# A change to a kernel

A Trainium2 kernel in raw Bass. Each change is traced through the code before it is run; then its result is given, and at the end why.

## The inputs

The reference program's inputs, by name, type and shape:

~~~text
x: float32 [64, 32, 512]
itok_B_0_15: int32 [64]
itok_Bx16_0_63: int32 [64, 16]
itok_B_207_1644: int32 [64]
itok_B_0_7: int32 [64]
L0_cond_weights: float32 [16, 32, 32]
L0_ffn_qweight: int32 [64, 512]
L0_ffn_qzeros: int32 [4, 64]
L0_ffn_scales: float16 [4, 512]
L0_ffn_bias: float16 [512]
L1_cond_Wq: float32 [4096, 512]
L1_cond_Wk: float32 [1024, 512]
L1_cond_Wv: float32 [1024, 512]
L1_cond_Wo: float32 [512, 4096]
L1_cond_q_norm_w: float32 [128]
L1_cond_k_norm_w: float32 [128]
L1_cond_k_cache: float32 [64, 32, 8, 128]
L1_cond_v_cache: float32 [64, 32, 8, 128]
L1_ffn_W_up: float32 [512, 512]
L1_ffn_gate_w: float32 [4, 512]
L1_ffn_expert_bias: float32 [4]
L1_ffn_lora_A: float32 [4, 8, 512]
L1_ffn_lora_B: float32 [4, 512, 8]
L2_cond_W: float32 [512, 512]
L2_cond_lora_A: float32 [16, 512, 16]
L2_cond_lora_B: float32 [16, 16, 512]
L2_ffn_w1q: float32 [1376, 128]
L2_ffn_a1: float32 [2, 512]
L2_ffn_b1: float32 [1376, 2]
L2_ffn_w3q: float32 [1376, 128]
L2_ffn_a3: float32 [2, 512]
L2_ffn_b3: float32 [1376, 2]
L2_ffn_w2q: float32 [512, 344]
L2_ffn_a2: float32 [2, 1376]
L2_ffn_b2: float32 [512, 2]
L3_cond_W: float32 [512, 512]
L3_cond_Wr: float32 [8, 512]
L3_cond_A: float32 [8, 16, 512]
L3_cond_B: float32 [8, 512, 16]
L3_ffn_qweight_t: int8 [512, 512]
L3_ffn_wscale: float32 [512]
L3_ffn_bias: float32 [512]
~~~

## The kernel

This version passes the check below. Parts that the changes do not touch are left out, as marked.

~~~python
from contextlib import ExitStack
import numpy as np
import concourse.bass as bass
from concourse import mybir
F32 = mybir.dt.float32
BF16 = mybir.dt.bfloat16
F16 = mybir.dt.float16
I32 = mybir.dt.int32
U32 = mybir.dt.uint32
ALU = mybir.AluOpType
ACT = mybir.ActivationFunctionType
AX = mybir.AxisListType
P = 128
B, S, HID = 64, 32, 512
KC = HID // P
GB = P // S
GROUPS = B // GB
D = 128
HQ, HK = 32, 8
REP = HQ // HK
HALVES = 2
HKH, HQH = HK // HALVES, HQ // HALVES
HT = HQH + HKH
PAGES, PSIZE, NPP = 64, 32, 16
L = NPP * PSIZE
# ... lines 26 to 32 stand in the diff
EPS = 1e-6
NEG = -1e30
def attention(nc, sb, pb, sem, wqkv, wo, dma_wqkv, dma_wo, x1T_d, tab_d, y_d, A, ident, iota, seqf, v_rows, load_beside):
    k_sb = sb("k_sb", [P, 2, NPP + 1, HKH, PSIZE], F32)
    v_sb = sb("v_sb", [P, 2, LC, HKH * D], F32)
    bt = sb("bt", [1, B * NPP], I32)
    v_row = sb("v_row", [P, GB, LC], U32)
    xT = sb("xT", [P, KC, P], F32)
# ... lines 41 to 78 stand in the diff
    projected, raw_copied, squared, summed = (sem(n) for n in ("projected", "raw_copied", "squared", "summed"))
    rstd_step, rope_step, half_made = sem("rstd_step"), sem("rope_step"), sem("half_made")
    q_turned, q_copied = sem("q_turned"), sem("q_copied")
    scored, masked, mask_made, exped = sem("scored"), sem("masked"), sem("mask_made"), sem("exped")
# ... lines 83 to 133 stand in the diff
            def load_w(half):
                for t in range(NT):
                    at = slice(512 * t, 512 * t + 512)
                    e.dma_start(wqkv[:, :, at], A["wqkv_w"][half][:, :, at]).then_inc(dma_wqkv[1][t], 16)
            def load_x(g):
                e.dma_start(xT[:, :, :], x1T_d[bass.ds(g, 1), :, :, :].rearrange("a p k n -> (a p) k n")).then_inc(dma_x, 16)
                e.dma_start(tab[:, :, :], tab_d[bass.ds(g, 1), :, :, :].rearrange("a p k n -> (a p) k n")).then_inc(dma_tab, 16)
            def load_rows(r):
                if not first(r):
                    for i in range(2):
                        e.wait_ge(dma_v[i], 16 * LC * 2 * r)
                e.tensor_copy(v_row[:, :, :], v_rows[:, bass.ds(r * (GB * LC), GB * LC)].rearrange("p (b c) -> p b c", b=GB)).then_inc(rows_ready, 1)
                e.wait_ge(rows_ready, r + 1)
            def load_v(r, b):
                wait(e, weighed, UNITS * r + HKH * (b - 1))
                e.sem_inc(passed, 1)
                for c in range(LC):
# ... lines 151 to 162 stand in the diff
                e.wait_ge(rstd_step, 4 * r + 2 * i + 1)
                e.tensor_tensor(rstd[:, h0:h1], ss[:, h0:h1], mhalf[:, h0:h1], ALU.pow).then_inc(rstd_step, 1)
                e.wait_ge(rstd_step, 4 * r + 2 * i + 2)
                e.wait_ge(raw_copied, NT * r + tiles)
                e.tensor_tensor(raw[:, h0:h1, :], raw[:, h0:h1, :], rstd[:, h0:h1].unsqueeze(2).broadcast_to([P, n, D]), ALU.mult).then_inc(rope_step, 1)
                done = done + 1
                e.wait_ge(rope_step, done)
                if i == 0:
                    e.wait_ge(dma_tab, 16 * (r + 1))
                    wait(e, q_turned, NQT * r)
                for a, m, t in parts[i]:
                    e.tensor_tensor(rot[:, a:a + m, :], raw[:, a:a + m, :], tab[:, t, :].unsqueeze(1).broadcast_to([P, m, D]), ALU.mult).then_inc(rope_step, 1)
                done = done + len(parts[i])
                for half, (to, of) in enumerate(((0, H2), (H2, 0))):
                    if half:
                        if gathers is not None:
                            gathers()
                        e.wait_ge(rope_step, done)
                    for a, m, t in parts[i]:
                        e.tensor_tensor(tmp[:, a - h0:a - h0 + m, :], raw[:, a:a + m, of:of + H2],
                                        tab[:, t + 1, to:to + H2].unsqueeze(1).broadcast_to([P, m, H2]), ALU.mult).then_inc(rope_step, 1)
                    done = done + len(parts[i])
                    e.wait_ge(rope_step, done)
                    e.tensor_tensor(rot[:, h0:h1, to:to + H2], rot[:, h0:h1, to:to + H2], tmp[:, 0:n, :], ALU.add).then_inc(rope_step, 1)
                    done = done + 1
                e.wait_ge(rope_step, done)
            def body(r, xg=None, weights=False):
                if last(r):
                    load_v(r, 2)
# ... lines 192 to 206 stand in the diff
            e.memset(mhalf[:, :], -0.5).then_inc(half_made, 1)
            e.wait_ge(half_made, 1)
            load_rows(0)
            load_v(0, 0)
            load_v(0, 1)
            e.dma_start(wo[:, :, :], A["wo_w"][0]).then_inc(dma_wo[0], 16)
            rotate(0, 0)
            rotate(0, 1)
            e.wait_ge(raw_copied, NT)
            load_x(1)
            body(0, 2)
            with e.Fori(1, GROUPS - 2) as r:
# ... lines 219 to 227 stand in the diff
            body(ROUNDS - 1)
            e.wait_ge(dma_k[1], 16 * NPP * 2 * ROUNDS)
# ... lines 230 to 415 stand in the diff
            def sums(r, t):
# ... lines 417 to 478 stand in the diff
C1, C2 = 6.28125, 0.0019350051879882812
C3 = 2 * PI - C1 - C2
COND_C, STATES = 32, 16
NIB = 8
XB = 4
FOLD = [("w2", (KC, HID)), ("w2t", (KC, HID)), ("b2", (2, HID)), ("b2t", (KC, 2 * P)), ("a13", (KC, 96)), ("w2f", (KC, P + 96)), ("b2f", (2, P + 96))]
FOLDED = P + 96
def embed(nc, sb, pb, sem, wqkv, wo, dma_wqkv, A, x1_d, x1T_d, tab_d, ident, seqf, v_rows):
    fold = inside(wo, FOLD)
    ps_wt = pb("ps_wt", [P, KC, P], F32)
    ps_bt = pb("ps_bt", [P, 2, P], F32)
    dma_fold, folded_v, turned_down, folded_a, out_fold = (sem(n) for n in ("a_dma_fold", "a_folded_v", "a_turned_down", "a_folded_a", "a_out_fold"))
    qw = sb("qw", [P, KC, HID], I32)
    sh = sb("sh", [P, 1], I32)
    qz = sb("qz", [P, KC, HID // NIB], I32)
    zz = sb("zz", [P, KC, HID], I32)
    diff = sb("diff", [P, KC, HID], F16)
    sc = sb("sc", [P, KC, HID], F16)
    wd = sb("wd", [P, KC, HID], F16)
    bias = sb("bias", [P, HID], F16)
    cond = sb("cond", [P, GROUPS], I32)
    row = sb("mix_row", [P, GROUPS], U32)
    packed = sb("packed", [P, GROUPS, S], F32)
# ... lines 502 to 505 left out
    invf = sb("invf", [P, D // 2], F32)
    w4 = sb("w4", [P, 4, D], F32)
    ang = sb("ang", [P, GROUPS, D // 2], F32)
    kk = sb("kk", [P, GROUPS, D // 2], F32)
    aa = sb("aa", [P, GROUPS, D // 2], F32)
    sn = sb("sn", [P, GROUPS, D // 2], F32)
    cs = sb("cs", [P, GROUPS, D // 2], F32)
    tabs = sb("tabs", [P, GROUPS, 4, D], F32)
    btx = sb("btx", [P, HALVES, B * LC], I32)
# ... lines 515 to 522 left out
    ps_y = [pb(f"ps_y{i}", [P, KC, P], F32) for i in range(2)]
    ps_f = [pb(f"ps_f{i}", [P, HID], F32) for i in range(2)]
    ps_x = [pb(f"ps_x{i}", [P, KC, P], F32) for i in range(2)]
# ... lines 526 to 534 left out
    def groups(e, body, between=None):
        for g in range(XB):
            body(g, g, 0, g % 2, g // 2)
        if between is not None:
            between()
        with e.Fori(1, GROUPS // XB - 1) as k:
# ... lines 541 to 546 left out
    def wait(e, s, n):
        if not isinstance(n, int) or n > 0:
            e.wait_ge(s, n)
    with nc.Block() as block:
        @block.sync
        def _(e):
# ... lines 553 to 555 left out
            def load(g, q):
                e.dma_start(xa[:, q, :], A["x_w"][bass.ds(g, 1), :, :].rearrange("a p n -> (a p) n")).then_inc(dma_x[q], 16)
            for to, of in ((sh, "shifts"), (qw, "qweight_w"), (qz, "qzeros_w"), (sc, "scales_w"), (bias, "bias0_w")):
                e.dma_start(to[:], A[of]).then_inc(dma_q, 16)
            for g in range(XB - 1):
                load(g, g)
            def store_xT(g, i):
                e.wait_ge(x1T_copied, g + 1)
                e.dma_start(x1T_d[bass.ds(g, 1), :, :, :].rearrange("a p k n -> (a p) k n"), x1T[:, i, :, :]).then_inc(out_xT[i], 16)
            def body(g, q, kq, i, k):
                if not (isinstance(g, int) and g + XB > GROUPS):
                    wait(e, x1_ready, g)
                    load(g + XB - 1, (q + XB - 1) % XB)
                e.wait_ge(x1_ready, g + 1)
                e.dma_start(x1_d[bass.ds(g, 1), :, :].rearrange("a p n -> (a p) n"), x1[:, i, :]).then_inc(out_x[i], 16)
                if not is_first(g):
                    store_xT(g - 1, 1 - i)
                if isinstance(g, int) and g == 1:
                    for name in ("w2", "w2t", "b2", "b2t", "a13"):
                        e.dma_start(fold[name], A["c_" + name]).then_inc(dma_fold, 16)
                if isinstance(g, int) and g == GROUPS - XB:
                    e.wait_ge(folded_v, 2)
                    e.wait_ge(folded_a, 2)
                    e.dma_start(A["c_w2f"], fold["w2f"]).then_inc(out_fold, 16)
                    e.dma_start(A["b2f"].rearrange("(c a) r n -> (a r) c n", c=2), fold["b2f"]).then_inc(out_fold, 16)
                for t in [t for t, n in enumerate(WEIGHTS_AT) if isinstance(g, int) and n == g]:
                    at = slice(512 * t, 512 * t + 512)
                    e.dma_start(wqkv[:, :, at], A["wqkv_w"][0][:, :, at]).then_inc(dma_wqkv[t], 16)
# ... lines 584 to 590 left out
        def _(e):
            e.memset(bd[:], 0.0).then_inc(bd_zero, 1)
            e.wait_ge(row_ready, 1)
            for g in range(GROUPS):
                e.indirect_dma_start(out=packed[:, g, :], out_offset=None, in_=A["cond_w"],
                                     in_offset=bass.IndirectOffsetOnAxis(ap=row[:, g:g + 1], axis=0)).then_inc(dma_mix, 16)
            done = [0]
            def step(ins):
                done[0] += 1
                ins.then_inc(chain_p, 1)
                e.wait_ge(chain_p, done[0])
# ... lines 602 to 604 left out
            step(e.tensor_scalar(posf[:], posf[:], offs[:, 0:1], None, ALU.add))
            HD = D // 2
            step(e.tensor_tensor(ang[:], posf[:].unsqueeze(2).broadcast_to([P, GROUPS, HD]), invf[:].unsqueeze(1).broadcast_to([P, GROUPS, HD]), ALU.mult))
            step(e.tensor_scalar(kk[:], ang[:], 1.0 / (2 * PI), MAGIC, ALU.mult, ALU.add))
            step(e.tensor_scalar(kk[:], kk[:], -MAGIC, None, ALU.add))
            for c in (C1, C2, C3):
                step(e.tensor_scalar(aa[:], kk[:], -c, None, ALU.mult))
                step(e.tensor_tensor(ang[:], ang[:], aa[:], ALU.add))
            step(e.tensor_scalar(ang[:], ang[:], 3.1415925, -3.1415925, ALU.min, ALU.max))
            e.sem_inc(ang_ready, 1)
            for h in range(HALVES):
                step(e.tensor_scalar(v_rows[:, h * B * LC:(h + 1) * B * LC], btx[:, h, :], float(PSIZE * HALVES), voff[:, h:h + 1], ALU.mult, ALU.add))
            step(e.tensor_copy(seqf[:], seqi[:]))
            e.wait_ge(trig, 2)
            step(e.tensor_tensor(cs[:], cs[:], cs[:], ALU.mult))
            step(e.tensor_scalar(cs[:], cs[:], -2.0, 1.0, ALU.mult, ALU.add))
            step(e.tensor_scalar(aa[:], sn[:], -1.0, None, ALU.mult))
            for s in (0, 2):
                for h in range(2):
                    at = slice(h * HD, h * HD + HD)
                    e.tensor_tensor(tabs[:, :, s, at], cs[:], w4[:, s, at].unsqueeze(1).broadcast_to([P, GROUPS, HD]), ALU.mult).then_inc(tab_ready, 1)
                    e.tensor_tensor(tabs[:, :, s + 1, at], (aa if h == 0 else sn)[:], w4[:, s + 1, at].unsqueeze(1).broadcast_to([P, GROUPS, HD]), ALU.mult).then_inc(tab_ready, 1)
# ... lines 627 to 630 left out
        def _(e):
            e.wait_ge(bd_ready, GB)
            def mix(g, q, kq, i):
                e.wait_ge(dma_x[q], 16 * (kq + 1))
                wait(e, mix_copied, g - 1)
# ... lines 636 to 638 left out
            def ffn(g, i):
                e.wait_ge(mix_copied, g + 1)
                wait(e, half_ready, g - 1)
# ... lines 642 to 644 left out
            def turn(g, i):
                e.wait_ge(x1_ready, g + 1)
                wait(e, x1T_copied, g - 1)
# ... lines 648 to 652 left out
            def body(g, q, kq, i, k):
                if not is_last(g):
                    mix(g + 1, (q + 1) % XB, kq + 1 if q == XB - 1 else kq, 1 - i)
                ffn(g, i)
                if not is_first(g):
                    turn(g - 1, 1 - i)
# ... lines 659 to 671 left out
        def _(e):
            for to, of in ((posi, "seq_tok"), (invf, "inv_freq"), (w4, "rope_w"), (btx, "bt_rows"), (voff, "row_off"), (seqi, "seq_all")):
                e.dma_start(to[:], A[of]).then_inc(dma_t, 16)
            def mix_copy(g, i):
                e.wait_ge(mixed, g + 1)
                wait(e, ffn_done, g - 1)
                e.activation(yT[:, i, :, :], ps_y[i][:, :, :], ACT.Copy).then_inc(mix_copied, 1)
            def turn_copy(g, i, k):
                e.wait_ge(x1_turned, g + 1)
                wait(e, out_xT[i], 16 * k)
                e.activation(x1T[:, i, :, :], ps_x[i][:, :, :], ACT.Copy).then_inc(x1T_copied, 1)
            mix_copy(0, 0)
            def body(g, q, kq, i, k):
                if not is_last(g):
                    mix_copy(g + 1, 1 - i)
                if not is_first(g):
                    turn_copy(g - 1, 1 - i, k - 1 if i == 0 else k)
            def sines():
                e.wait_ge(ang_ready, 1)
                e.activation(sn[:], ang[:], ACT.Sin).then_inc(trig, 1)
                e.activation(cs[:], ang[:], ACT.Sin, scale=0.5).then_inc(trig, 1)
                e.wait_ge(turned_down, 1)
                e.activation(fold["w2f"][:, :, P:FOLDED], ps_wt[:, :, 0:96], ACT.Copy).then_inc(folded_a, 1)
                e.wait_ge(turned_down, 2)
                e.activation(fold["b2f"][:, :, P:FOLDED], ps_bt[:, :, 0:96], ACT.Copy).then_inc(folded_a, 1)
# ... lines 697 to 699 left out
        def _(e):
            done = [0]
            def step(ins):
                done[0] += 1
                ins.then_inc(chain_v, 1)
                e.wait_ge(chain_v, done[0])
            e.wait_ge(dma_c, 32)
            e.tensor_scalar(row[:, :], cond[:, :], float(COND_C), offs[:, 0:1], ALU.mult, ALU.add).then_inc(row_ready, 1)
# ... lines 708 to 714 left out
            e.tensor_tensor(wd[:], diff[:], sc[:], ALU.mult).then_inc(deq, 1)
# ... lines 716 to 720 left out
            def body(g, q, kq, i, k):
                e.wait_ge(ffn_done, g + 1)
                e.tensor_copy(f16[:, i, :], ps_f[i][:, :]).then_inc(half_ready, 1)
                e.wait_ge(half_ready, g + 1)
                e.tensor_tensor(s16[:, i, :], f16[:, i, :], bias[:], ALU.add).then_inc(sum_ready, 1)
                e.wait_ge(sum_ready, g + 1)
                wait(e, out_x[i], 16 * k)
                wait(e, x1_turned, g - 1)
                e.tensor_tensor(x1[:, i, :], xa[:, q, :], s16[:, i, :], ALU.add).then_inc(x1_ready, 1)
# ... lines 730 to 744 left out
BF = mybir.dt.bfloat16
# ... lines 746 to 759 left out
def tail(nc, sb, pb, sem, there, wo, dma_beside, A, x1_d, y_d, out_d, ident):
    w = {}
    loads = []
    after = inside(wo, AFTER)
# ... lines 764 to 803 left out
    xT = two("xT", [P, KC, P])
# ... lines 805 to 824 left out
    qf, qb, qT = two("qf", [P, HID]), two("qb", [P, HID], BF), two("qT", [P, KC, P], BF)
    bank = [[pb(f"c_ps{p}{i}", [P, 512], F32) for i in range(4)] for p in range(2)]
# ... lines 827 to 834 left out
    setup, passed, padded = sem("c_setup"), sem("c_passed"), sem("c_padded")
# ... lines 836 to 844 left out
    with nc.Block() as block:
# ... lines 846 to 867 left out
            def body(k):
                for p in range(2):
                    if not (isinstance(k, int) and k == I_STEPS - 1):
                        e.wait_ge(event["c_done"], 2 * k + p + 1)
                        load(k + 1, p)
                for p in range(2):
                    e.wait_ge(event["out_ready"], 2 * k + p + 1)
                    e.dma_start(out_d[bass.ds(2 * k + p, 1), :, :].rearrange("a p n -> (a p) n"), outb[p][:, :]).then_inc(stored[p], 16)
# ... lines 876 to 1036 left out
        def _(e):
# ... lines 1038 to 1046 left out
            done = [0]
# ... lines 1048 to 1168 left out
def program(nc, A, out):
# ... lines 1170 to 1172 left out
    y_d = nc.dram_tensor("y_scratch", (ROUNDS, P, HID), F32, kind="Internal").ap()
# ... lines 1174 to 1176 left out
    def tools(ctx):
        return (lambda n, s, d: ctx.enter_context(nc.sbuf_tensor(n, s, d)),
                lambda n, s, d: ctx.enter_context(nc.psum_tensor(n, s, d)))
    with ExitStack() as whole:
        sem = lambda n: whole.enter_context(nc.semaphore(n))
        sb, _ = tools(whole)
        ident = sb("ident_sb", [P, P], F32)
        iota = sb("iota_sb", [P, KEYS], F32)
        seqf = sb("seqf", [P, HALVES * B], F32)
# ... lines 1186 to 1193 left out
        with ExitStack() as both:
            sb, _ = tools(both)
            wqkv = sb("wqkv", [P, KC, (HQH + 2 * HKH) * D], F32)
            wo = sb("wo", [P, HQH, HID], F32)
# ... lines 1198 to 1202 left out
            with ExitStack() as ctx:
                sb, pb = tools(ctx)
                embed(nc, sb, pb, sem, wqkv, wo, dma_wqkv[0], A, x1_d, x1T_d, tab_d, ident, seqf, v_rows)
            with ExitStack() as ctx:
                sb, pb = tools(ctx)
                attention(nc, sb, pb, sem, wqkv, wo, dma_wqkv, dma_wo, x1T_d, tab_d, y_d, A, ident, iota, seqf, v_rows, load_beside)
            with ExitStack() as ctx:
                sb, pb = tools(ctx)
# ... lines 1211 to 1293 left out
~~~

## The check

Each version is built for the chip and then run in the instruction-level simulator with its race detector on. The run must end, and the outputs must be finite and agree with the reference within bounds. A version can fail by a data race, a semaphore race, a deadlock, NaN or inf, wrong values, a read of memory that it has not written, or a refusal by the build. The simulator fills memory that was never written with NaN and refuses most reads of bytes that still belong to an earlier tile. The race detector takes semaphore waits and drains, with what follows from them, as order. Queue order serves between TensorE's matmuls and transposes, except in the row-tile case below; on another engine it does not order a compute instruction's write after an earlier compute instruction's read, whatever the distance. It also counts as data races, when nothing orders them, two engines on one PSUM bank and 32-partition quadrant, reads included; two matmuls from different row tiles of one tiling mode into one bank and quadrant; and two Pool instructions in which different Q7 cores both read or both write the same 16 partitions, the cores being counted from each operand's start partition. A wait on an engine's compute instruction covers its earlier compute instructions. Most reads of SBUF or PSUM bytes last written under another tensor's name are refused, padding included.

## Change 1, to the kernel above

~~~diff
--- before.py
+++ after.py
@@ -26,7 +26,7 @@
 LC = L // P
 KEYS = L + S
 PAGES1 = NPP + 1 - P // PSIZE
-KEYS1, KEYS2 = PAGES1 * PSIZE, P
+KEYS1 = PAGES1 * PSIZE
 ROUNDS = HALVES * GROUPS
 UNITS = GB * HKH
 SCALE = 1.0 / float(np.sqrt(D))
@@ -41,38 +41,34 @@
     tab = sb("tab", [P, 4, D], F32)
     raw = sb("raw", [P, HT, D], F32)
     v_raw = sb("v_raw", [P, HKH * D], F32)
-    sq = sb("sq", [P, 2, 512], F32)
     ss = sb("ss", [P, HT], F32)
     rstd = sb("rstd", [P, HT], F32)
     mhalf = sb("mhalf", [P, HT], F32)
     rot = sb("rot", [P, HT, D], F32)
     tmp = sb("tmp", [P, 3 * HT // 5, D // 2], F32)
-    qT = sb("qT", [P, HKH, GB, REP, S], F32)
+    qT = sb("qT", [P, 2, HKH, GB, REP, S], F32)
     kT_new = sb("kT_new", [P, HKH, P], F32)
     v_new = sb("v_new", [P, GB, HKH * D], F32)
-    mask = sb("mask", [P, GB, KEYS], BF16)
-    s_new = sb("s_new", [P, 2, HKH, KEYS2], F32)
-    nmax_new = sb("nmax_new", [P, 2], F32)
-    s_sb = sb("s_sb", [P, 2, KEYS], F32)
+    mask = sb("mask", [P, 2, KEYS], BF16)
     nmax = sb("nmax", [P, 2], F32)
     rsum = sb("rsum", [P, 2], F32)
     rinv = sb("rinv", [P, 2], F32)
-    p_total = sb("p_total", [P, 2], F32)
     p_sb = sb("p_sb", [P, 2, KEYS], F32)
     pT = sb("pT", [P, 2, LC, P], F32)
     pT_new = sb("pT_new", [P, 2, P], F32)
-    oT = sb("oT", [P, HQH, P], F32)
+    oT = sb("oT", [P, 2, HQH, P], F32)
     y_sb = sb("y_sb", [P, HID], F32)
-    ps_s = [pb(f"ps_s{i}", [P, L], F32) for i in range(2)]
-    ps_new = pb("ps_new", [P, 512], F32)
+    FROM, TURNED = 512 - KEYS1, 768
+    ps_s = [pb(f"ps_s{i}", [P, 1024], F32) for i in range(2)]
     ps_pT = pb("ps_pT", [P, LC * P], F32)
-    ps_pTn = pb("ps_pTn", [P, 512], F32)
-    ps_oT = pb("ps_oT", [P, P], F32)
+    ps_oT = pb("ps_oT", [P, 512], F32)
     ps_t = [pb(f"ps_t{i}", [P, 512], F32) for i in range(2)]
-    ps_q = [ps_new, ps_s[0], ps_s[1], ps_pT, ps_pTn]
+    scores = lambda u: ps_s[u % 2][:, FROM:FROM + KEYS]
+    turned_new = lambda u: ps_s[u % 2][:, TURNED:TURNED + P]
+    o_part = lambda u: ps_oT[:, (u % 2) * P:(u % 2) * P + P]
     dma_x, dma_tab, dma_bt = (sem(n) for n in ("dma_x", "dma_tab", "dma_bt"))
-    dma_vn, v_cleared = sem("dma_vn"), sem("v_cleared")
-    new_scored, new_copied, new_ready, placed, rows_ready = (sem(n) for n in ("new_scored", "new_copied", "new_ready", "placed", "rows_ready"))
+    dma_vn = [sem(f"dma_vn{b}") for b in range(GB)]
+    v_cleared, placed, rows_ready = (sem(n) for n in ("v_cleared", "placed", "rows_ready"))
     dma_k = [sem(f"dma_k{i}") for i in range(2)]
     dma_v = [sem(f"dma_v{i}") for i in range(2)]
     dma_y = sem("dma_y")
@@ -83,51 +79,79 @@
     p_turned, p_copied_a, p_copied_v = sem("p_turned"), sem("p_copied_a"), sem("p_copied_v")
     weighed, inverted, normed, o_copied = (sem(n) for n in ("weighed", "inverted", "normed", "o_copied"))
     wo_done, y_copied = sem("wo_done"), sem("y_copied")
+    passed = sem("passed")
     NT = (HQH + 2 * HKH) * D // 512
     NQT = HT * D // 512
-    TILE_AT = [0, 1, 2, 4, 7, 14]
-    EARLY = 1
+    STEPS, STEPS1 = 15, 6
+    TURN_AT = {8: 0, 9: 1, 10: 2, 11: 3, 12: 4}
+    OUT_AT = {6: (0, 2), 7: (2, 4), 8: (4, 5), 9: (5, 7), 10: (7, 8), 11: (8, 10), 12: (10, 11), 13: (11, 13), 14: (13, 14), 15: (14, 16)}
+    PLACE_AT = {0: (0, 1), 4: (0, 2), 8: (0, 3), 13: (1, 0)}
     bank_of = lambda t: (t + 1) % 2
-    passed = sem("passed")
     def wait(e, s, n):
         if not isinstance(n, int) or n > 0:
             e.wait_ge(s, n)
     def rounds(e, body):
         body(0)
-        body(1)
-        with e.Fori(2, ROUNDS - 1) as r:
+        with e.Fori(1, ROUNDS - 1) as r:
             body(r)
         body(ROUNDS - 1)
+    def pairs(e, body):
+        body(0, 0)
+        body(1, 1)
+        with e.Fori(1, GROUPS // 2 - 1) as k:
+            for i in range(2):
+                body(2 * k + i, i)
+        for r in range(GROUPS - 2, GROUPS + 2):
+            body(r, r % 2)
+        with e.Fori(GROUPS // 2 + 1, GROUPS - 1) as k:
+            for i in range(2):
+                body(2 * k + i, i)
+        body(ROUNDS - 2, 0)
+        body(ROUNDS - 1, 1)
     is_ = lambda r, n: isinstance(r, int) and r == n
     last = lambda r: is_(r, ROUNDS - 1)
     first = lambda r: is_(r, 0)
+    def ahead(r, u, n):
+        if u + n < UNITS:
+            return r, u + n
+        return None if last(r) else (r + 1, u + n - UNITS)
     with nc.Block() as block:
         @block.sync
         def _(e):
             e.dma_start(bt[:, :], A["block_table"]).then_inc(dma_bt, 16)
             e.wait_ge(dma_bt, 16)
+            def load_new(r, a):
+                wait(e, weighed, UNITS * (r - 1) + HKH * (a + 1))
+                e.wait_ge(raw_copied, NT * (r + 1))
+                e.dma_start(v_new[P - S:P, a, :], v_raw[S * a:S * a + S, :]).then_inc(dma_vn[a], 16)
             def body(r, half, g):
                 for b in range(GB):
-                    if b == 1:
-                        wait(e, weighed, UNITS * r)
-                        e.wait_ge(raw_copied, NT * (r + 1))
-                        for a in range(GB):
-                            e.dma_start(v_new[P - S:P, a, :], v_raw[S * a:S * a + S, :]).then_inc(dma_vn, 16)
                     pages = [e.value_load(bt[0:1, bass.ds(g * (GB * NPP) + b * NPP + j, 1)], min_val=0, max_val=PAGES - 1)
                              for j in range(NPP)]
                     wait(e, scored, UNITS * r + HKH * (b - 1))
                     for j, page in enumerate(pages):
                         e.dma_start(k_sb[:, b % 2, j, :, :], A["kT"][bass.ds(page * HALVES + half, 1), :, :, :].rearrange("a d h s -> (a d) h s")).then_inc(dma_k[b % 2], 16)
-                if not first(r):
-                    e.wait_ge(y_copied, r)
-                    e.dma_start(y_d[bass.ds(r - 1, 1), :, :].rearrange("a p n -> (a p) n"), y_sb[:, :]).then_inc(dma_y, 16)
+                    if b < 2 and not first(r):
+                        load_new(r, b + 2)
+                    if b == 1 and first(r):
+                        for a in range(GB):
+                            e.wait_ge(raw_copied, NT)
+                            e.dma_start(v_new[P - S:P, a, :], v_raw[S * a:S * a + S, :]).then_inc(dma_vn[a], 16)
+                    if b == 1 and not first(r) and not is_(r, 1):
+                        e.wait_ge(y_copied, r - 1)
+                        e.dma_start(y_d[bass.ds(r - 2, 1), :, :].rearrange("a p n -> (a p) n"), y_sb[:, :]).then_inc(dma_y, 16)
+                    if b >= 2 and not last(r):
+                        load_new(r + 1, b - 2)
             body(0, 0, 0)
-            with e.Fori(1, GROUPS) as g:
+            body(1, 0, 1)
+            with e.Fori(2, GROUPS) as g:
                 body(g, 0, g)
-            with e.Fori(0, GROUPS) as g:
+            with e.Fori(0, GROUPS - 1) as g:
                 body(g + GROUPS, 1, g)
-            e.wait_ge(y_copied, ROUNDS)
-            e.dma_start(y_d[ROUNDS - 1, :, :], y_sb[:, :]).then_inc(dma_y, 16)
+            body(ROUNDS - 1, 1, GROUPS - 1)
+            for r in range(ROUNDS - 2, ROUNDS):
+                e.wait_ge(y_copied, r + 1)
+                e.dma_start(y_d[r, :, :], y_sb[:, :]).then_inc(dma_y, 16)
             e.wait_ge(dma_y, 16 * ROUNDS)
         @block.gpsimd
         def _(e):
@@ -151,12 +175,11 @@
                     e.indirect_dma_start(out=v_sb[:, b % 2, c, :], out_offset=None, in_=A["v_rows_w"],
                                          in_offset=bass.IndirectOffsetOnAxis(ap=v_row[:, b, c:c + 1], axis=0)).then_inc(dma_v[b % 2], 16)
             H2 = D // 2
-            STEPS = 15
             parts = [[(0, 12, 0)], [(12, HQH - 12, 0), (HQH, HKH, 2)]]
             def rotate(r, i, gathers=None):
                 h0, h1 = ((0, 12), (12, HT))[i]
                 n, tiles = h1 - h0, (3, NQT)[i]
-                done = STEPS * r + 6 * i
+                done = STEPS * r + STEPS1 * i
                 e.wait_ge(summed, NQT * r + tiles)
                 e.sem_inc(passed, 1)
                 e.tensor_scalar(ss[:, h0:h1], ss[:, h0:h1], 1.0 / D, EPS, ALU.mult, ALU.add).then_inc(rstd_step, 1)
@@ -192,15 +215,15 @@
                     load_v(r, 3)
                     return
                 rotate(r + 1, 0, lambda: load_v(r, 2))
+                rotate(r + 1, 1)
                 load_v(r, 3)
-                rotate(r + 1, 1)
-                load_rows(r + 1)
-                load_v(r + 1, 0)
                 e.wait_ge(raw_copied, NT * (r + 2))
                 if xg is not None:
                     load_x(xg)
                 if weights:
                     load_w(1)
+                load_rows(r + 1)
+                load_v(r + 1, 0)
                 load_v(r + 1, 1)
             e.dma_start(xT[:, :, :], x1T_d[0]).then_inc(dma_x, 16)
             e.dma_start(tab[:, :, :], tab_d[0]).then_inc(dma_tab, 16)
@@ -219,9 +242,9 @@
                 body(r, r + 2)
             body(GROUPS - 2, 0, weights=True)
             body(GROUPS - 1, 1)
+            body(GROUPS, 2)
             e.wait_ge(wo_done, GROUPS)
             e.dma_start(wo[:, :, :], A["wo_w"][1]).then_inc(dma_wo[1], 16)
-            body(GROUPS, 2)
             with e.Fori(GROUPS + 1, ROUNDS - 2) as r:
                 body(r, r + (2 - GROUPS))
             body(ROUNDS - 2)
@@ -230,186 +253,182 @@
             load_beside(e)
         @block.tensor
         def _(e):
-            def project(r, t):
+            def project(r, t, k0, k1):
+                if k0 == 0:
+                    if t == 0:
+                        e.wait_ge(dma_x, 16 * (r + 1))
+                        wait(e, q_copied, NQT * r)
+                    if t == 1:
+                        wait(e, y_copied, r - 2)
+                    if is_(r, 0) or is_(r, GROUPS):
+                        e.wait_ge(dma_wqkv[1 if is_(r, GROUPS) else 0][t], 16)
+                    if t >= 2:
+                        e.wait_ge(summed, NQT * r + t - 1)
+                for k in range(k0, k1):
+                    m = e.matmul(ps_t[bank_of(t)][:, :], xT[:, k, :], wqkv[:, k, 512 * t:512 * t + 512], start=k == 0, stop=k == KC - 1)
+                if k1 == KC:
+                    m.then_inc(projected, 1)
+            def turn_q(r, t):
+                e.wait_ge(rope_step, STEPS * r + STEPS1 if t < 3 else STEPS * (r + 1))
                 if t == 0:
-                    e.wait_ge(dma_x, 16 * (r + 1))
-                if is_(r, 0) or is_(r, GROUPS):
-                    e.wait_ge(dma_wqkv[1 if is_(r, GROUPS) else 0][t], 16)
-                if t == 1:
-                    wait(e, y_copied, r - 1)
-                wait(e, raw_copied, NT * r + max(t - 1, 0))
-                for k in range(KC):
-                    m = e.matmul(ps_t[bank_of(t)][:, :], xT[:, k, :], wqkv[:, k, 512 * t:512 * t + 512], start=k == 0, stop=k == KC - 1)
-                m.then_inc(projected, 1)
-            def turn_q(r, tiles):
-                e.wait_ge(rope_step, 15 * (r + 1))
-                for t in tiles:
-                    s, n = ((new_copied, GB * r), (masked, UNITS * r), (masked, UNITS * r), (p_copied_a, 2 * UNITS * r), (p_copied_v, UNITS * r))[t]
-                    if t != 2:
-                        wait(e, s, n)
-                    for h in range(4):
-                        m = e.transpose(ps_q[t][:, h * P:(h + 1) * P], rot[:, 4 * t + h, :], ident[:, :])
-                    m.then_inc(q_turned, 1)
-            OUT_FIRST = 6
-            def out_product(r, h0, h1):
+                    e.wait_ge(summed, NQT * (r + 1))
+                else:
+                    e.wait_ge(q_copied, NQT * r + t)
+                for h in range(4):
+                    m = e.transpose(ps_t[1][:, h * P:(h + 1) * P], rot[:, 4 * t + h, :], ident[:, :])
+                m.then_inc(q_turned, 1)
+            def out_product(r, i, h0, h1):
                 if h0 == 0:
+                    if is_(r, 0) or is_(r, GROUPS):
+                        e.wait_ge(dma_wo[1 if is_(r, GROUPS) else 0], 16)
                     e.wait_ge(o_copied, UNITS * (r + 1))
-                    e.wait_ge(raw_copied, NT * (r + 2) if not last(r) else NT * (r + 1))
+                    wait(e, y_copied, r)
+                    e.wait_ge(raw_copied, NT * ROUNDS if is_(r, ROUNDS - 1) or is_(r, ROUNDS - 2) else NT * (r + 3))
                 for h in range(h0, h1):
-                    m = e.matmul(ps_t[0][:, :], oT[:, h, :], wo[:, h, :], start=h == 0, stop=h == HQH - 1)
+                    m = e.matmul(ps_t[0][:, :], oT[:, i, h, :], wo[:, h, :], start=h == 0, stop=h == HQH - 1)
                 if h1 == HQH:
                     m.then_inc(wo_done, 1)
-            def score(r, u):
+            def score(r, u, i):
                 b, h = divmod(u, HKH)
                 n = UNITS * r + u
+                if u == 0:
+                    e.wait_ge(q_copied, NQT * (r + 1))
                 if h == 0:
                     e.wait_ge(dma_k[b % 2], 16 * NPP * (2 * r + b // 2 + 1))
                     e.wait_ge(placed, GB * r + b + 1)
-                    wait(e, new_copied, GB * r + b)
-                    for i in range(HKH):
-                        m = e.matmul(ps_new[:, i * KEYS2:(i + 1) * KEYS2], qT[:, i, b, :, :].rearrange("p r s -> p (r s)"),
-                                     k_sb[:, b % 2, PAGES1:NPP + 1, i, :], start=True, stop=True)
-                    m.then_inc(new_scored, 1)
-                wait(e, masked, n - 1)
-                e.matmul(ps_s[u % 2][:, 0:KEYS1], qT[:, h, b, :, :].rearrange("p r s -> p (r s)"), k_sb[:, b % 2, 0:PAGES1, h, :],
-                         start=True, stop=True).then_inc(scored, 1)
+                wait(e, normed, n - 1)
+                q = qT[:, i, h, b, :, :].rearrange("p r s -> p (r s)")
+                e.matmul(ps_s[u % 2][:, FROM:512], q, k_sb[:, b % 2, 0:PAGES1, h, :], start=True, stop=True)
+                e.matmul(ps_s[u % 2][:, 512:FROM + KEYS], q, k_sb[:, b % 2, PAGES1:NPP + 1, h, :], start=True, stop=True).then_inc(scored, 1)
             def turn_p(r, u):
                 n = UNITS * r + u
                 e.wait_ge(normed, n + 1)
-                wait(e, p_copied_a, 2 * n)
+                wait(e, p_copied_a, n)
+                wait(e, p_copied_v, n - 1)
                 for c in range(LC):
                     e.transpose(ps_pT[:, c * P:(c + 1) * P], p_sb[:, u % 2, c * P:(c + 1) * P], ident[:, :])
-                wait(e, p_copied_v, n)
-                e.transpose(ps_pTn[:, 0:P], p_sb[:, u % 2, KEYS - P:KEYS], ident[:, :]).then_inc(p_turned, 1)
+                e.transpose(turned_new(u), p_sb[:, u % 2, KEYS - P:KEYS], ident[:, :]).then_inc(p_turned, 1)
             def weigh(r, u):
                 b, h = divmod(u, HKH)
                 n = UNITS * r + u
-                if u == 0:
-                    e.wait_ge(dma_vn, 16 * GB * (r + 1))
                 if first(r) and u == 0:
                     e.wait_ge(v_cleared, 1)
                 if h == 0:
+                    e.wait_ge(dma_vn[b], 16 * (r + 1))
                     e.wait_ge(dma_v[b % 2], 16 * LC * (2 * r + b // 2 + 1))
-                wait(e, o_copied, n)
+                wait(e, o_copied, n - 1)
+                e.wait_ge(p_copied_a, n + 1)
                 for c in range(LC):
-                    if c % 2 == 0:
-                        e.wait_ge(p_copied_a, 2 * n + 1 + c // 2)
-                    e.matmul(ps_oT[:, :], v_sb[:, b % 2, c, h * D:(h + 1) * D], pT[:, u % 2, c, :], start=c == 0, stop=False)
+                    e.matmul(o_part(u), v_sb[:, b % 2, c, h * D:(h + 1) * D], pT[:, u % 2, c, :], start=c == 0, stop=False)
                 e.wait_ge(p_copied_v, n + 1)
-                e.matmul(ps_oT[:, :], v_new[:, b, h * D:(h + 1) * D], pT_new[:, u % 2, :], start=False, stop=True).then_inc(weighed, 1)
-            def body(r):
-                turn_q(r, range(EARLY, NQT))
-                if not first(r):
-                    if is_(r, GROUPS + 1):
-                        e.wait_ge(dma_wo[1], 16)
-                    out_product(r - 1, 0, OUT_FIRST)
-                e.wait_ge(q_copied, NQT * (r + 1))
-                score(r, 0)
-                score(r, 1)
-                if not first(r):
-                    out_product(r - 1, OUT_FIRST, HQH)
-                turn_p(r, 0)
+                e.matmul(o_part(u), v_new[:, b, h * D:(h + 1) * D], pT_new[:, u % 2, :], start=False, stop=True).then_inc(weighed, 1)
+            def body(r, i):
                 for u in range(UNITS):
-                    if u in TILE_AT and not last(r):
-                        project(r + 1, TILE_AT.index(u))
-                    if u + 2 < UNITS:
-                        score(r, u + 2)
-                    if u == UNITS - 1 and not last(r):
-                        turn_q(r + 1, range(EARLY))
+                    h0, h1 = (u, u + 1) if last(r) else OUT_AT[u] if u in OUT_AT else (0, 0)
+                    if ahead(r, u, 2) is not None:
+                        score(*ahead(r, u, 2), i if u + 2 < UNITS else 1 - i)
+                    if u < NT and not last(r):
+                        project(r + 1, u, 0, 2)
+                    if h0 < h1 and not first(r):
+                        out_product(r - 1, 1 - i, h0, h0 + 1)
+                    if u in TURN_AT and not last(r):
+                        turn_q(r + 1, TURN_AT[u])
+                    if ahead(r, u, 1) is not None:
+                        turn_p(*ahead(r, u, 1))
+                    if u < NT and not last(r):
+                        project(r + 1, u, 2, KC)
+                    if h0 + 1 < h1 and not first(r):
+                        out_product(r - 1, 1 - i, h0 + 1, h1)
                     weigh(r, u)
-                    if u + 1 < UNITS:
-                        turn_p(r, u + 1)
             for t in range(NT):
-                project(0, t)
-            turn_q(0, range(EARLY))
-            body(0)
-            e.wait_ge(dma_wo[0], 16)
-            with e.Fori(1, GROUPS - 1) as r:
-                body(r)
-            body(GROUPS - 1)
-            body(GROUPS)
-            body(GROUPS + 1)
-            with e.Fori(GROUPS + 2, ROUNDS - 1) as r:
-                body(r)
-            body(ROUNDS - 1)
-            out_product(ROUNDS - 1, 0, HQH)
+                project(0, t, 0, KC)
+            for t in range(NQT):
+                turn_q(0, t)
+            score(0, 0, 0)
+            score(0, 1, 0)
+            turn_p(0, 0)
+            pairs(e, body)
+            out_product(ROUNDS - 1, 1, 0, HQH)
         @block.scalar
         def _(e):
             def raw_copy(r, t):
                 e.wait_ge(projected, NT * r + t + 1)
                 if t == 0:
-                    wait(e, rope_step, 15 * r)
+                    wait(e, rope_step, STEPS * r)
                 if t < NQT:
-                    wait(e, summed, NQT * r + max(t - 1, 0))
-                    e.activation(sq[:, t % 2, :], ps_t[bank_of(t)][:, :], ACT.Square).then_inc(squared, 1)
                     e.activation(raw[:, 4 * t:4 * t + 4, :], ps_t[bank_of(t)][:, :].rearrange("p (h d) -> p h d", h=4), ACT.Copy).then_inc(raw_copied, 1)
+                    e.wait_ge(raw_copied, NT * r + t + 1)
+                    e.activation(ps_t[bank_of(t)][:, :], ps_t[bank_of(t)][:, :], ACT.Square).then_inc(squared, 1)
                 else:
-                    wait(e, dma_vn, 16 * GB * r)
+                    for a in range(GB):
+                        wait(e, dma_vn[a], 16 * r)
                     e.activation(v_raw[:, :], ps_t[bank_of(t)][:, :], ACT.Copy).then_inc(raw_copied, 1)
             def exp(r, u):
                 n = UNITS * r + u
                 e.wait_ge(masked, n + 1)
-                wait(e, p_turned, n - 1)
-                e.activation(p_sb[:, u % 2, :], s_sb[:, u % 2, :], ACT.Exp, bias=nmax[:, u % 2:u % 2 + 1], scale=-1.0,
+                e.activation(scores(u), scores(u), ACT.Exp, bias=nmax[:, u % 2:u % 2 + 1], scale=-1.0,
                              accum_out=rsum[:, u % 2:u % 2 + 1]).then_inc(exped, 1)
             def copy_pT(r, u):
                 n = UNITS * r + u
                 e.wait_ge(p_turned, n + 1)
                 wait(e, weighed, n - 1)
-                for c in (0, 2):
-                    e.activation(pT[:, u % 2, c:c + 2, :], ps_pT[:, c * P:(c + 2) * P].rearrange("p (c n) -> p c n", c=2), ACT.Copy).then_inc(p_copied_a, 1)
-            def copy_oT(r, u):
+                e.activation(pT[:, u % 2, :, :], ps_pT[:, :].rearrange("p (c n) -> p c n", c=LC), ACT.Copy).then_inc(p_copied_a, 1)
+            def copy_oT(r, u, i):
                 b, h = divmod(u, HKH)
                 n = UNITS * r + u
                 e.wait_ge(weighed, n + 1)
                 if u == 0:
-                    wait(e, wo_done, r)
-                e.activation(oT[:, REP * h:REP * h + REP, S * b:S * b + S],
-                             ps_oT[:, :].rearrange("p (h s) -> p h s", h=REP), ACT.Copy).then_inc(o_copied, 1)
+                    wait(e, wo_done, r - 1)
+                e.activation(oT[:, i, REP * h:REP * h + REP, S * b:S * b + S],
+                             o_part(u).rearrange("p (h s) -> p h s", h=REP), ACT.Copy).then_inc(o_copied, 1)
             def copy_y(r):
                 e.wait_ge(wo_done, r + 1)
                 wait(e, dma_y, 16 * r)
                 e.activation(y_sb[:, :], ps_t[0][:, :], ACT.Copy).then_inc(y_copied, 1)
-            def copy_q(r, tiles):
-                for t in tiles:
-                    e.wait_ge(q_turned, NQT * r + t + 1)
-                    if t == 0:
-                        wait(e, scored, UNITS * r)
-                    if t < HKH:
-                        to, of = qT[:, t, :, :, :].rearrange("p b r s -> p r b s"), ps_q[t][:, :].rearrange("p (r b s) -> p r b s", r=REP, b=GB)
-                    else:
-                        to, of = kT_new[:, :, :], ps_q[t][:, :].rearrange("p (h n) -> p h n", h=HKH)
-                    e.activation(to, of, ACT.Copy).then_inc(q_copied, 1)
+            def copy_q(r, t, i):
+                e.wait_ge(q_turned, NQT * r + t + 1)
+                if t == 0:
+                    wait(e, scored, UNITS * (r - 1))
+                if t < HKH:
+                    to, of = qT[:, i, t, :, :, :].rearrange("p b r s -> p r b s"), ps_t[1][:, :].rearrange("p (r b s) -> p r b s", r=REP, b=GB)
+                else:
+                    wait(e, placed, GB * r)
+                    to, of = kT_new[:, :, :], ps_t[1][:, :].rearrange("p (h n) -> p h n", h=HKH)
+                e.activation(to, of, ACT.Copy).then_inc(q_copied, 1)
             def place(r, b):
                 if b == 0:
                     e.wait_ge(q_copied, NQT * (r + 1))
-                wait(e, new_scored, GB * r + b - 1)
+                wait(e, scored, UNITS * r + HKH * (b - 1))
                 e.activation(k_sb[:, b % 2, NPP, :, :], kT_new[:, :, S * b:S * b + S], ACT.Copy).then_inc(placed, 1)
-            def body(r):
-                copy_q(r, range(EARLY, NQT))
-                place(r, 0)
-                place(r, 1)
-                exp(r, 0)
-                exp(r, 1)
-                if not first(r):
-                    copy_y(r - 1)
-                copy_pT(r, 0)
+            def body(r, i):
                 for u in range(UNITS):
-                    if u in TILE_AT and not last(r):
-                        raw_copy(r + 1, TILE_AT.index(u))
-                    if u in (1, 4):
-                        place(r, 2 if u == 1 else 3)
-                    if u + 2 < UNITS:
-                        exp(r, u + 2)
-                    if u == UNITS - 1 and not last(r):
-                        copy_q(r + 1, range(EARLY))
-                    copy_oT(r, u)
-                    if u + 1 < UNITS:
-                        copy_pT(r, u + 1)
+                    if u > 0:
+                        copy_oT(r, u - 1, i)
+                    elif not first(r):
+                        copy_oT(r - 1, UNITS - 1, 1 - i)
+                        if not is_(r, 1):
+                            copy_y(r - 2)
+                    if 1 <= u <= NT and not last(r):
+                        raw_copy(r + 1, u - 1)
+                    if u in PLACE_AT and not (last(r) and PLACE_AT[u][0]):
+                        place(r + PLACE_AT[u][0], PLACE_AT[u][1])
+                    if ahead(r, u, 2) is not None:
+                        exp(*ahead(r, u, 2))
+                    if ahead(r, u, 1) is not None:
+                        copy_pT(*ahead(r, u, 1))
+                    if u in TURN_AT and not last(r):
+                        copy_q(r + 1, TURN_AT[u], 1 - i)
             for t in range(NT):
                 raw_copy(0, t)
-            copy_q(0, range(EARLY))
-            rounds(e, body)
+            for t in range(NQT):
+                copy_q(0, t, 0)
+            place(0, 0)
+            exp(0, 0)
+            exp(0, 1)
+            copy_pT(0, 0)
+            pairs(e, body)
+            copy_oT(ROUNDS - 1, UNITS - 1, 1)
+            copy_y(ROUNDS - 2)
             copy_y(ROUNDS - 1)
         @block.vector
         def _(e):
@@ -417,62 +436,58 @@
                 e.wait_ge(squared, NQT * r + t + 1)
                 if t == 0:
                     wait(e, rstd_step, 4 * r)
-                e.tensor_reduce(ss[:, 4 * t:4 * t + 4], sq[:, t % 2, :].rearrange("p (h d) -> p h d", h=4), AX.X, ALU.add).then_inc(summed, 1)
+                e.tensor_reduce(ss[:, 4 * t:4 * t + 4], ps_t[bank_of(t)][:, :].rearrange("p (h d) -> p h d", h=4), AX.X, ALU.add).then_inc(summed, 1)
             def make_mask(r, b):
-                e.tensor_scalar(mask[:, b, :], iota[:, :], seqf[:, bass.ds(GB * r + b, 1)], NEG, ALU.is_ge, ALU.mult).then_inc(mask_made, 1)
-            def mask_scores(r, u):
+                e.tensor_scalar(mask[:, b % 2, :], iota[:, :], seqf[:, bass.ds(GB * r + b, 1)], NEG, ALU.is_ge, ALU.mult).then_inc(mask_made, 1)
+            def mask_next(r, u):
                 b, h = divmod(u, HKH)
-                n = UNITS * r + u
-                if h == 0:
-                    e.wait_ge(new_scored, GB * r + b + 1)
-                    e.tensor_copy(s_new[:, b % 2, :, :], ps_new[:, :].rearrange("p (h s) -> p h s", h=HKH)).then_inc(new_copied, 1)
-                    e.wait_ge(mask_made, GB * r + b + 1)
-                    e.wait_ge(new_copied, GB * r + b + 1)
-                wait(e, exped, n - 1)
-                e.sem_inc(passed, 1)
-                e.tensor_tensor_reduce(out=s_sb[:, u % 2, KEYS1:KEYS], in0=s_new[:, b % 2, h, :], in1=mask[:, b, KEYS1:KEYS], scale=-SCALE, scalar=3e38,
-                                       op0=ALU.add, op1=ALU.min, accum_out=nmax_new[:, u % 2:u % 2 + 1]).then_inc(new_ready, 1)
-                e.wait_ge(scored, n + 1)
-                e.wait_ge(new_ready, n + 1)
-                e.sem_inc(passed, 1)
-                e.tensor_tensor_reduce(out=s_sb[:, u % 2, 0:KEYS1], in0=ps_s[u % 2][:, 0:KEYS1], in1=mask[:, b, 0:KEYS1], scale=-SCALE,
-                                       scalar=nmax_new[:, u % 2:u % 2 + 1], op0=ALU.add, op1=ALU.min,
-                                       accum_out=nmax[:, u % 2:u % 2 + 1]).then_inc(masked, 1)
                 if h == 1:
                     if b < GB - 1:
                         make_mask(r, b + 1)
                     elif not last(r):
                         make_mask(r + 1, 0)
+            def mask_scores(r, u):
+                b, h = divmod(u, HKH)
+                n = UNITS * r + u
+                if h == 0:
+                    e.wait_ge(mask_made, GB * r + b + 1)
+                e.wait_ge(scored, n + 1)
+                e.sem_inc(passed, 1)
+                e.tensor_tensor_reduce(out=scores(u), in0=scores(u), in1=mask[:, b % 2, :], scale=-SCALE, scalar=3e38,
+                                       op0=ALU.add, op1=ALU.min, accum_out=nmax[:, u % 2:u % 2 + 1]).then_inc(masked, 1)
             def norm(r, u):
                 n = UNITS * r + u
                 e.wait_ge(exped, n + 1)
                 e.reciprocal(rinv[:, u % 2:u % 2 + 1], rsum[:, u % 2:u % 2 + 1]).then_inc(inverted, 1)
                 e.wait_ge(inverted, n + 1)
-                e.tensor_scalar(p_sb[:, u % 2, :], p_sb[:, u % 2, :], rinv[:, u % 2:u % 2 + 1], None, ALU.mult, ALU.add,
-                                accum_out=p_total[:, u % 2:u % 2 + 1]).then_inc(normed, 1)
+                wait(e, p_turned, n - 1)
+                e.tensor_scalar(p_sb[:, u % 2, :], scores(u), rinv[:, u % 2:u % 2 + 1], None, ALU.mult).then_inc(normed, 1)
             def copy_pT(r, u):
                 n = UNITS * r + u
                 e.wait_ge(p_turned, n + 1)
                 wait(e, weighed, n - 1)
-                e.tensor_copy(pT_new[:, u % 2, :], ps_pTn[:, 0:P]).then_inc(p_copied_v, 1)
+                e.tensor_copy(pT_new[:, u % 2, :], turned_new(u)).then_inc(p_copied_v, 1)
             def body(r):
-                mask_scores(r, 0)
-                norm(r, 0)
-                mask_scores(r, 1)
-                copy_pT(r, 0)
                 for u in range(UNITS):
-                    if u + 1 < UNITS:
-                        norm(r, u + 1)
-                    if u + 2 < UNITS:
-                        mask_scores(r, u + 2)
-                    if u in TILE_AT[:NQT] and not last(r):
-                        sums(r + 1, TILE_AT.index(u))
-                    if u + 1 < UNITS:
-                        copy_pT(r, u + 1)
+                    if ahead(r, u, 2) is not None:
+                        mask_scores(*ahead(r, u, 2))
+                    if 1 <= u <= NQT and not last(r):
+                        sums(r + 1, u - 1)
+                    if ahead(r, u, 2) is not None:
+                        norm(*ahead(r, u, 2))
+                    if ahead(r, u, 1) is not None:
+                        copy_pT(*ahead(r, u, 1))
+                    if ahead(r, u, 2) is not None:
+                        mask_next(*ahead(r, u, 2))
             make_mask(0, 0)
             e.memset(v_new[0:P - S, :, :], 0.0).then_inc(v_cleared, 1)
             for t in range(NQT):
                 sums(0, t)
+            for u in range(2):
+                mask_scores(0, u)
+                norm(0, u)
+                mask_next(0, u)
+            copy_pT(0, 0)
             rounds(e, body)
 MAGIC = 12582912.0
 PI = float(np.pi)
~~~

### Trace

1. The diff, in order.
- `KEYS2` is removed. `KEYS1` = 13*32 = 416.
- Buffers: `qT` and `oT` gain a slot index of 2. `mask` goes from 4 slots to 2. `sq`, `s_new`, `nmax_new`, `s_sb` and `p_total` go.
- PSUM: `ps_s[i]` becomes 1024 fp32, `ps_oT` 512, and `ps_new` and `ps_pTn` go. The lambdas `scores`, `turned_new` and `o_part` appear.
- Semaphores: `dma_vn` is split by `b`; `new_*` go.
- Schedule tables `TURN_AT`, `OUT_AT` and `PLACE_AT`, plus `pairs` and `ahead`.
- Sync: `load_new`, and `y_d` stores one round later.
- Pool: load order in `body`, and the second `wo` load moves after `body(GROUPS, 2)`.
- TensorE: all helpers and `body`.
- ScalarE: in-place Square and Exp, and copies one unit later.
- VectorE: masking in PSUM, `norm` from PSUM to `p_sb`, and two units of lookahead.

2. Space. PSUM: 2*2 banks for `ps_s`, 1 for `ps_pT`, 1 for `ps_oT`, 2 for `ps_t`, so 8 of 8. SBUF: `qT` +8192 and `oT` +8192; `sq` -4096, `s_new` -4096, `s_sb` -4352, `mask` -2176, and the small ones -16. The net is +1648 bytes per partition, which is small; the full total cannot be formed.

3. Score layout. `FROM` = 96, so scores occupy columns 96..639. The first matmul writes 96..511 (416 columns, bank 0), the second 512..639 (128 columns, bank 1). Each stays in one bank. `turned_new` is 768..895, also in bank 1 of the same `ps_s[u % 2]`. Engine operands are legal: `mask_scores` has one PSUM tensor and one SBUF tensor, and its output is fp32.

4. Does the projection stream hold together? NT = 6, NQT = 5. `project(r+1, u, ...)` ends in PE body u, and `raw_copy(r+1, u-1)` runs in Scalar body u. Tile t >= 2 waits `summed` for t-2, the former user of its bank. Tile 0 waits `q_copied` (bank 1) and tile 1 waits `y_copied`. Square in place follows `e.wait_ge(raw_copied, NT * r + t + 1)`, and the reduce follows `squared`. `turn_q(.., 0)` waits for all five sums before it reuses bank 1. This closes.

5. Deadlock over rounds? In body(r), `out_product(r-1)` at u=6 wants `raw_copied` NT*(r+2). The last of these is `raw_copy(r+1, 5)` in Scalar body 6, fed by PE body 5. `turn_q(r+1, 3)` at u=11 needs STEPS*(r+2). Pool's `rotate(r+1, 0)` passes its gathers at `weighed` 16r+4, and `rotate(r+1, 1)` needs sums, `raw_copied` and `tab`. `place(r+1, 0)` at u=13 follows `copy_q(r+1, 4)` at u=12, before `score(r+1, 0)` at PE u=14. In the last round, `out_product(ROUNDS-2)` at u=0 needs `o_copied` 16*(ROUNDS-1), given by Scalar's first copy of that body. No cycle is found.

6. New V rows. In round 0 all four `a` are loaded after `raw_copied` 6. Later, a=0,1 go in round r-1 after `weighed` 16(r-1)+4(a+1), and a=2,3 at the start of round r under the same formula. `raw_copy` tile 5 waits `dma_vn[a]` at 16r before it overwrites `v_raw`. The per-`b` semaphore is read by `e.wait_ge(dma_vn[b], 16 * (r + 1))`. Closed.

7. Moved `wo` load. Pool's `body(GROUPS, 2)` needs work only from rounds GROUPS and GROUPS+1. `wo_done` GROUPS then comes from PE's body(GROUPS), and `dma_wo[1]` is waited for in `out_product(GROUPS)` during body(GROUPS+1). Closed.

8. Is bank 1 of `ps_s` kept to one engine at a time? `turn_p(u)` writes `turned_new(u)` and raises `p_turned`. VectorE then does `e.tensor_copy(pT_new[:, u % 2, :], turned_new(u))`. The next writer of that bank is `score(u+2)`, whose second matmul writes 512..639. Its guard is `wait(e, normed, n - 1)`.
First trip: before `pairs`, PE issues `turn_p(0, 0)`, which waited for `normed` 1. Body 0, u=0 then issues `score(0, 2)`: n=2, so `normed` >= 1, already met. It has h=2 and u != 0, so there is no `dma_k`, `placed` or `q_copied` wait. VectorE's order is norm(0), mask_scores(1), norm(1), copy_pT(0). The copy is after `normed` 1 and gives `p_copied_v` 1. PE first waits for that value in `weigh(0, 0)`, after `score(0, 2)`.

9. Could a transitive wait order step 8? The copy waits for `p_turned` 1, which orders it after the transpose only. `score(0, 2)` waits for nothing later on VectorE than norm(0). Its columns miss 768..895, so no byte is lost. The bank and all four quadrants are shared, though, and the check counts a PE write against a VectorE read there as a race. The Trainium skill's page on PSUM also calls this pair a collision at disjoint columns of a bank.
Middle trip, u=5: `score(7)` waits `normed` 16r+6, and PE has last waited for `p_copied_v` 16r+5 in `weigh(4)`. The copy of unit 5 gives 16r+6. The gap is still open. At the end of the run `ahead` gives None for u=14 and 15, so only there is there no such score.

10. `ps_oT`: both `o_part` halves lie in one bank. `weigh(u)` has `wait(e, o_copied, n - 1)`, which covers units up to u-2. `copy_oT(u-1)` runs on ScalarE in body u. `p_copied_a` n+1 comes from body u-1, before that copy. At n=1, `weigh(0, 1)` waits `o_copied` 0 (skipped) and `p_copied_a` 2, given in Scalar body 0. `copy_oT(0, 0)` is in Scalar body 1. TensorE writes columns 128..255 while ScalarE may read 0..127 of the same bank. A second conflict of the same kind.

11. Other reuse. `norm` waits `p_turned` n-1 before it rewrites `p_sb`. `exp` waits `masked` n+1, behind the reciprocal of n-2 on VectorE. `turn_p` waits `p_copied_a` n before `ps_pT`. `mask` slot b+1 is rewritten after norm(h=1), whose `exped` wait covers earlier mask reads. `copy_q` of tile 4 waits `placed` GB*r. These close.

12. Weighing. Numbers and bytes come out right and no cycle is seen. Two bank shares lack order: `score(u+2)` against the VectorE copy of `turned_new(u)`, met first at `score(0, 2)`, and `weigh(u)` against `copy_oT(u-1)` one unit later. Neither depends on an omitted line, and no wait orders either on any schedule. The forecast is a data race by PSUM bank, first in `ps_s[0]` bank 1.

Verdict before the run: it fails with a data race (chance of passing: 4 in 100).

### Result

The version failed with a data race.

~~~text
PsumBankConflict: PSUM bank conflict (core 0): DVE READ(ps_s0) and the earlier PE WRITE(ps_s0) both use PSUM bank 1, partitions 0-31, and nothing orders them: the earlier instruction is PE instruction #271 and engine DVE is only synchronized with PE instructions through #269.
Prior Instruction I-8300 :  PE Matmult out=[dt.float32@ps_s0_set+512:[[1024, 128], [1, 128]]] in=[dt.float32@k_sb_set+1728:[[4352, 128], [128, 4], [1, 32]], dt.float32@qT_set+1024:[[4096, 128], [1, 128]]] start_tensor_calc=True stop_tensor_calc=True tile_size=(128, 128) tile_position=(0, 0)  update:S[scored]++1
Current Instruction I-15738 : DVE TensorCopy wait:S[p_turned]>=1 out=[dt.float32@pT_new_set:[[256, 128], [1, 128]]] in=[dt.float32@ps_s0_set+768:[[1024, 128], [1, 128]]]  update:S[p_copied_v]++1
~~~

## Trying a fix

Steps 8 and 9 found this: PE #271 is the second matmul of `score(0, 2)`, #269 the `turned_new(0)` transpose, I-15738 the VectorE copy. `score` must wait for `p_copied_v`, which also covers `normed`. Step 10's `ps_oT` share needs `o_copied` at n.

~~~diff
--- before.py
+++ after.py
@@ -297,5 +297,5 @@
                     e.wait_ge(dma_k[b % 2], 16 * NPP * (2 * r + b // 2 + 1))
                     e.wait_ge(placed, GB * r + b + 1)
-                wait(e, normed, n - 1)
+                wait(e, p_copied_v, n - 1)
                 q = qT[:, i, h, b, :, :].rearrange("p r s -> p (r s)")
                 e.matmul(ps_s[u % 2][:, FROM:512], q, k_sb[:, b % 2, 0:PAGES1, h, :], start=True, stop=True)
@@ -317,5 +317,5 @@
                     e.wait_ge(dma_vn[b], 16 * (r + 1))
                     e.wait_ge(dma_v[b % 2], 16 * LC * (2 * r + b // 2 + 1))
-                wait(e, o_copied, n - 1)
+                wait(e, o_copied, n)
                 e.wait_ge(p_copied_a, n + 1)
                 for c in range(LC):
~~~

The copy of unit u now precedes `score(u+2)`, and `copy_oT(u-1)` precedes `weigh(u)`. Both producers need only TensorE work of body u-1 or earlier, so neither wait closes a cycle; the first three trips and the round boundary agree. No space is added. The remaining risk is a hidden fault elsewhere in this large rewrite, in DMA or semaphore order or in omitted lines. A pass is likely. Chance of passing: 80 in 100.

The patched version passed the check.

The run confirms that `score` behind `p_copied_v` removes the reported conflict and that both waits together close no cycle (not run on a chip). The `o_copied` hunk was not tested alone. The patch cures both bank shares. It gives up any overlap of `score(u+2)` with `mask_scores(u+1)`, `exp(u+1)` and `norm(u+1)`, which all come before the copy of unit u, and of `weigh(u)` with `copy_oT(u-1)`. The `p_copied_v` wait could also stand before the second matmul, with the `normed` wait kept, since the first writes another bank (not run).

## Why change 1 failed

The rule comes from the check: two engines on one bank and quadrant must be ordered, reads included. In the kernel before the change, `ps_pTn` was a tensor of its own, and `wait(e, p_copied_v, n)` stood before each write of it by `turn_p`. `weigh` waited for `o_copied` n.

The Trainium skill's PSUM page says such an overlap raises `PSUM_COLLISION` even at disjoint columns, and the read mostly returns wrong data. A chip would be harmed whenever the two overlap in time (not run).

The trace in hindsight. Step 8 decided it, down to the pair in the message.

Step 9 is false in "so no byte is lost", and step 12 in "Numbers and bytes come out right". The columns are disjoint, but the PSUM page says a colliding read mostly returns wrong values.

Step 12 is also too strong in "no wait orders either on any schedule". In rounds 1 to ROUNDS-2, `out_product(r-1)` at u=6 waits for `raw_copied` NT*(r+2), which ScalarE raises after `copy_oT(r, 5)`, so `weigh(r, 6)` is ordered after that copy. In the last round the `o_copied` wait of `out_product` at u=0 does the same for `weigh(ROUNDS-1, 0)`. The other units, n = 1 among them, have no such wait.

Step 10's second fault has no run of its own: no message names it. At n = 1 `wait(e, o_copied, n - 1)` asks for nothing, so `weigh(0, 1)` may meet `copy_oT(0, 0)` in one bank. The patched version waits for `o_copied` n, and its pass shows no cycle there. That pass also bears out the lack of a cycle in steps 5 to 7, which the failing run did not settle.

To carry over. When a small PSUM result is packed into the spare columns of a bank that another engine uses, check that the other engine's accesses to that bank and quadrant, its next write above all, are ordered against the copy that reads the result, and count banks and quadrants, not columns. When a single buffer that two engines use becomes two halves of one bank in the same quadrants, a wait loosened by one no longer protects it by itself.
